# A change to a kernel

A Trainium2 kernel in Tile for eight cores. Each change is traced through the code before it is run; then its result is given, and at the end why.

## The inputs

From the reference program:

~~~python
kernel_name = 'mk_xattn_ffn_d1_seqx_r4_258176'
~~~

The reference program's inputs, by name, type and shape, before any split over the cores:

~~~text
x: bfloat16 [32, 100, 256]
ctx_1024: bfloat16 [32, 361, 256]
L0_xattn_Wq: bfloat16 [256, 256]
L0_xattn_bq: bfloat16 [256]
L0_xattn_Wk: bfloat16 [256, 256]
L0_xattn_bk: bfloat16 [256]
L0_xattn_Wv: bfloat16 [256, 256]
L0_xattn_bv: bfloat16 [256]
L0_xattn_gamma: bfloat16 [256]
L0_xattn_beta: bfloat16 [256]
L0_ffn_ln_g: bfloat16 [256]
L0_ffn_ln_b: bfloat16 [256]
L0_ffn_rW: bfloat16 [256, 8]
L0_ffn_rb: bfloat16 [8]
L0_ffn_W1: bfloat16 [8, 256, 512]
L0_ffn_b1: bfloat16 [8, 512]
L0_ffn_W2: bfloat16 [8, 512, 256]
L0_ffn_b2: bfloat16 [8, 256]
~~~

## The kernel

This version passes the check below.

~~~python
from concourse import mybir
import concourse.bass as bass
from concourse.libnrt import (
    PhysicalAddress,
    get_dma_mask_from_physical,
    logical_to_physical_core_id,
)
F = mybir.ActivationFunctionType
A = mybir.AluOpType
X = mybir.AxisListType.X
BF = mybir.dt.bfloat16
F32 = mybir.dt.float32
I32 = mybir.dt.int32
EPS = 1e-5
NB, SQ, SK, D, H, DH, E, HF = 4, 100, 361, 256, 16, 16, 8, 512
T = NB * SQ
KW = 368
CORES = ("core_a", "core_b", "hbm")
def input_shard_spec():
    return {"x": (CORES, None, None), "ctx_1024": (CORES, None, None)}
def rows(t):
    return t[:].flatten_outer_dims()
def to_rank0(arm):
    rank = arm.logical % 8
    dst = logical_to_physical_core_id(arm.logical - rank, arm.node_id_4 & 1, trn_type="TRN2")
    pa = PhysicalAddress.from_phys(dst)
    assert pa.rid == arm.pa.rid
    masks = []
    for r in range(1, 8):
        src = logical_to_physical_core_id(arm.logical - rank + r, arm.node_id_4 & 1, trn_type="TRN2")
        masks.append(get_dma_mask_from_physical(src, dst))
    incs = sum(bin(m).count("1") for m in masks)
    return rank, pa, masks[rank - 1] if rank else 0, incs
def kernel(tc, ins, outs):
    nc = tc.nc
    with (
        tc.sbuf_pool(name="const", bufs=1) as cp,
        tc.sbuf_pool(name="work", bufs=2) as wk,
        tc.psum_pool(name="ps_st", bufs=2) as ps_st,
        tc.psum_pool(name="ps_mm", bufs=3) as ps_mm,
        tc.psum_pool(name="ps_av", bufs=1) as ps_av,
        tc.manual_schedule(engines={mybir.EngineType.Pool, mybir.EngineType.PE, mybir.EngineType.DVE, mybir.EngineType.Activation, mybir.EngineType.SP}),
    ):
        fast_path(tc, nc, ins, outs, cp, wk, ps_st, ps_mm, ps_av)
def fast_path(tc, nc, ins, outs, cp, wk, ps_st, ps_mm, ps_av):
    x = cp.tile([128, NB, D], BF, name="x")
    xin = rows(ins["x"])
    for b in range(NB):
        n = 4 if b < NB - 1 else 3
        nc.sync.dma_start(out=x[0:32 * n, b, :], in_=bass.AP(tensor=xin.tensor, offset=b * SQ * D, ap=[[25 * D, n], [D, 32], [1, D]]))
    nc.scalar.dma_start(out=x[96:121, NB - 1, :], in_=xin[NB * SQ - 25:NB * SQ, :])
    nc.scalar.dma_start(out=x[121:128, NB - 1, :], in_=xin[0:7, :])
    wn = {}
    for n in ("k", "q", "v"):
        wn[n] = cp.tile([128, 2, D], BF, name="wn" + n)
        nc.scalar.dma_start(out=wn[n][:], in_=ins["L0_xattn_W" + n][:].rearrange("(c p) i -> p c i", p=128))
    cT = [cp.tile([128, 2, KW], BF, name=f"cT{b}") for b in range(NB)]
    starts = [0, SK, 2 * SK, NB * SK - KW]
    ctx = rows(ins["ctx_1024"])
    for b in range(NB):
        nc.sync.dma_start_transpose(out=cT[b][:], in_=ctx[starts[b]:starts[b] + KW, :])
    ones = cp.tile([128, 128], BF, name="ones")
    nc.gpsimd.memset(ones[:], 1.0)
    ident = cp.tile([128, 128], BF, name="ident")
    nc.gpsimd.affine_select(out=ident[:], in_=ones[:], pattern=[[-1, 128]], compare_op=A.is_equal, fill=0.0, base=0, channel_multiplier=1)
    sel = cp.tile([128, 4, 25], BF, name="sel")
    nc.gpsimd.tensor_copy(sel[:], ident[:].rearrange("p (g r) -> p g r", r=32)[:, :, 0:25])
    mh = cp.tile([128, 2 * NB], F32, name="mh")
    nc.gpsimd.memset(mh[:], -0.5)
    mi = cp.tile([128, 4], I32, name="mi")
    nc.gpsimd.iota(mi[:], pattern=[[-16, 4]], base=64, channel_multiplier=1)
    vr = cp.tile([38, 128], BF, name="vr")
    nc.scalar.dma_start(out=vr[32:34, :], in_=ins["L0_xattn_bq"][:].rearrange("(c p) -> c p", p=128))
    nc.scalar.dma_start(out=vr[34:36, :], in_=ins["L0_ffn_ln_g"][:].rearrange("(c p) -> c p", p=128))
    nc.scalar.dma_start(out=vr[36:38, :], in_=ins["L0_ffn_ln_b"][:].rearrange("(c p) -> c p", p=128))
    nc.scalar.dma_start(out=vr[0:32, :], in_=ins["L0_ffn_b1"][:].rearrange("e (c p) -> (e c) p", p=128))
    mi2 = cp.tile([128, 4], I32, name="mi2")
    nc.vector.tensor_scalar(mi2[:], mi[:], 63, None, A.bitwise_and)
    mask = cp.tile([128, 4], F32, name="mask")
    nc.vector.tensor_scalar(mask[:], mi2[:], 16.0, None, A.is_lt)
    mv1 = cp.tile([128, NB, 2], F32, name="mv1")
    rs1 = cp.tile([128, NB], F32, name="rs1")
    dec = cp.tile([128, NB, D], BF, name="dec")
    def ln1(lo, hi):
        for b in range(lo, hi):
            st = wk.tile([128, 6], F32, name="bst")
            nc.vector.bn_stats(st[:], x[:, b, :])
            nc.vector.bn_aggr(mv1[:, b, :], st[:])
        ve1 = wk.tile([128, NB], F32, name="ve1")
        nc.vector.tensor_scalar(ve1[:, lo:hi], mv1[:, lo:hi, 1], EPS, None, A.add)
        nc.gpsimd.tensor_tensor(rs1[:, lo:hi], ve1[:, lo:hi], mh[:, lo:hi], A.pow)
        for b in range(lo, hi):
            nc.vector.tensor_scalar(dec[:, b, :], x[:, b, :], mv1[:, b, 0:1], rs1[:, b:b + 1], A.subtract, A.mult)
    ln1(0, 1)
    bv = cp.tile([128, D], BF, name="bv")
    gam = cp.tile([128, D], BF, name="gam")
    bet = cp.tile([128, D], BF, name="bet")
    rb = cp.tile([SQ, E], BF, name="rb")
    for t, n in ((bv, "L0_xattn_bv"), (bet, "L0_xattn_beta"), (gam, "L0_xattn_gamma"), (rb, "L0_ffn_rb")):
        nc.sync.dma_start(out=t[:], in_=ins[n][:].partition_broadcast(t.shape[0]))
    rW = cp.tile([128, 2, E], BF, name="rW")
    nc.sync.dma_start(out=rW[:], in_=ins["L0_ffn_rW"][:].rearrange("(c p) e -> p c e", p=128))
    b2 = cp.tile([E, D], BF, name="b2")
    nc.sync.dma_start(out=b2[:], in_=ins["L0_ffn_b2"][:, :])
    w1 = [cp.tile([128, 4, 2, HF], BF, name=f"w1{h}") for h in range(2)]
    w2 = [cp.tile([128, 4, 4, D], BF, name=f"w2{h}") for h in range(2)]
    for h in range(2):
        es = slice(4 * h, 4 * h + 4)
        nc.sync.dma_start(out=w1[h][:], in_=ins["L0_ffn_W1"][es].rearrange("e (c p) f -> p e c f", p=128))
        nc.sync.dma_start(out=w2[h][:], in_=ins["L0_ffn_W2"][es].rearrange("e (c p) f -> p e c f", p=128))
    wT = {}
    def wtrans(n, eng):
        wT[n] = cp.tile([128, 2, D], BF, name="wT" + n)
        p = ps_mm.tile([128, 2, D], BF, name="mm")
        for i in range(2):
            for o in range(2):
                nc.tensor.transpose(p[:, i, 128 * o:128 * o + 128], wn[n][:, o, 128 * i:128 * i + 128], ident[:])
        eng(wT[n][:], p[:])
    wtrans("k", nc.scalar.copy)
    vps = ps_mm.tile([128, 38], BF, name="mm")
    nc.tensor.transpose(vps[:], vr[:], ident[0:38, 0:38])
    vT = cp.tile([128, 38], F32, name="vT")
    nc.vector.tensor_copy(vT[:], vps[:])
    b1c = lambda e, c: vT[:, 4 * e + c:4 * e + c + 1]
    bqc = lambda c: vT[:, 32 + c:33 + c]
    lgc = lambda c: vT[:, 34 + c:35 + c]
    lbc = lambda c: vT[:, 36 + c:37 + c]
    wtrans("q", nc.scalar.copy)
    kT = [cp.tile([128, 2, KW], BF, name=f"kT{b}") for b in range(NB)]
    va = [cp.tile([128, 3, H, 32], BF, name=f"va{b}") for b in range(NB)]
    for b in range(NB):
        nc.gpsimd.memset(va[b][:, :, :, DH:32], 0.0)
        nc.gpsimd.memset(va[b][:, :, :, DH:DH + 1], 1.0)
    unit = cp.tile([1, 4, 32], BF, name="unit")
    nc.gpsimd.memset(unit[:], 0.0)
    nc.gpsimd.memset(unit[:, :, DH:DH + 1], 1.0)
    NP = 8
    pts = [cp.tile([128, 3 * 800], BF, name=f"pt{i}") for i in range(NP)]
    io8 = cp.tile([SQ, E], F32, name="io8")
    io8i = cp.tile([SQ, E], I32, name="io8i")
    nc.gpsimd.iota(io8i[:], pattern=[[1, E]], base=0, channel_multiplier=0)
    nc.gpsimd.tensor_copy(io8[:], io8i[:])
    ee = cp.tile([SQ, NB], F32, name="ee")
    nc.gpsimd.memset(ee[:], 2.718281828459045)
    zz = cp.tile([E, 400], BF, name="zz")
    nc.gpsimd.memset(zz[:], 0.0)
    qm = [cp.tile([128, 2, 4, 100 * n], BF, name=f"qm{i}") for i, n in enumerate((1, 3))]
    def qproj(i):
        lo, hi = ((0, 1), (1, 4))[i]
        n = 100 * (hi - lo)
        dps = ps_mm.tile([128, 2, 512], BF, name="mm")
        for b in range(lo, hi):
            for c in range(2):
                nc.tensor.transpose(dps[:, c, (b - lo) * 128:(b - lo + 1) * 128], dec[:, b, 128 * c:128 * c + 128], ident[:])
        dT = cp.tile([128, 2, n], BF, name=f"dT{i}")
        for c in range(2):
            nc.vector.tensor_copy(dT[:, c, :].rearrange("p (g r) -> p g r", r=25), dps[:, c, 0:128 * (hi - lo)].rearrange("p (g r) -> p g r", r=32)[:, :, 0:25])
        for o in range(2):
            qps = ps_mm.tile([128, n], F32, name="mm")
            for c in range(2):
                nc.tensor.matmul(qps[:], wT["q"][:, c, 128 * o:128 * o + 128], dT[:, c, :], start=c == 0, stop=c == 1)
            qs = wk.tile([128, n], BF, name=f"qs{i}")
            nc.scalar.activation(qs[:], qps[:], F.Identity, bias=bqc(o))
            for m in range(4):
                nc.vector.tensor_scalar(qm[i][:, o, m, :], qs[:], mask[:, m:m + 1], None, A.mult)
    def qmask(b, r, o):
        return qm[0][r, o, :, :] if b == 0 else qm[1][r, o, :, (b - 1) * SQ:b * SQ]
    xb = cp.tile([128, NB, D], F32, name="xb")
    x1 = cp.tile([128, NB, D], F32, name="x1")
    mv2 = cp.tile([128, NB, 2], F32, name="mv2")
    mv3 = cp.tile([128, NB, 2], F32, name="mv3")
    rcd = cp.tile([128, NB, H], F32, name="rcd")
    s0 = cp.tile([128, NB, D], BF, name="s0")
    lg = cp.tile([SQ, NB, E], F32, name="lg")
    zT = [cp.tile([128, 2, 2 * SQ], BF, name=f"zT{g}") for g in range(2)]
    def kproj(b):
        for o in range(2):
            kps = ps_mm.tile([128, KW], F32, name="mm")
            for c in range(2):
                nc.tensor.matmul(kps[:], wT["k"][:, c, 128 * o:128 * o + 128], cT[b][:, c, :], start=c == 0, stop=c == 1)
            if b == 0:
                nc.scalar.copy(kT[b][:, o, :], kps[:])
            else:
                nc.vector.tensor_copy(kT[b][:, o, :], kps[:])
    def vproj(b):
        for c3 in range(3):
            vps = ps_mm.tile([128, D], F32, name="mm")
            for c in range(2):
                nc.tensor.matmul(vps[:], cT[b][:, c, 120 * c3:120 * c3 + 128], wT["v"][:, c, :], start=c == 0, stop=c == 1)
            nc.vector.tensor_tensor(va[b][:, c3, :, 0:DH], vps[:].rearrange("p (h d) -> p h d", h=H), bv[:].rearrange("p (h d) -> p h d", h=H), A.add)
        if b == NB - 1:
            nc.gpsimd.memset(va[b][0:KW - SK, 0, :, :], 0.0)
    def krows(b, c3):
        return 120 if c3 < 2 else (121 if b < NB - 1 else 128)
    def scores(b, o):
        pt = pts[(2 * b + o) % NP]
        for c3 in range(3):
            st = ps_st.tile([128, 2, 512], F32, name="st")
            for j in range(2):
                r = slice(64 * j, 64 * j + 64)
                nc.tensor.matmul(st[:, j, 0:400], kT[b][r, o, 120 * c3:120 * c3 + 128], qmask(b, r, o), start=True, stop=True)
            nc.scalar.activation(pt[:, 800 * c3:800 * c3 + 800].rearrange("p (j n) -> p j n", j=2), st[:, :, 0:400], F.Exp)
    def values(b, o, avp):
        pt = pts[(2 * b + o) % NP]
        if o == 0:
            nc.tensor.matmul(avp[:, 4 * SQ:512], unit[:].rearrange("p g c -> p (g c)"), ones[0:1, 0:512 - 4 * SQ], start=True, stop=True)
        for m in range(4):
            for c3 in range(3):
                k = krows(b, c3)
                for j in range(2):
                    g = 2 * o + j
                    c = 800 * c3 + 400 * j + 100 * m
                    nc.tensor.matmul(avp[32 * g:32 * g + 32, SQ * m:SQ * m + SQ], va[b][0:k, c3, 4 * g + m, :], pt[0:k, c:c + SQ], start=c3 == 0, stop=c3 == 2)
    def post(b):
        g, gb = divmod(b, 2)
        avp = avs[b]
        nc.gpsimd.tensor_tensor(xb[:, b, :], x[:, b, :], bet[:], A.add)
        tp = wk.tile([128, H, 32], F32, name="tp")
        nc.vector.transpose(out=tp[:], in_=avp[:].rearrange("p (r j) -> p j r", j=H))
        nc.vector.reciprocal(rcd[:, b, :], tp[:, :, DH])
        yield
        z = wk.tile([128, D], F32, name="z")
        nc.vector.tensor_tensor(z[:].rearrange("q (h d) -> q h d", h=H), tp[:, :, 0:DH], rcd[:, b, :].unsqueeze(2).to_broadcast([128, H, DH]), A.mult)
        r = wk.tile([128, D], F32, name="r")
        nc.vector.tensor_tensor(r[:], z[:], dec[:, b, :], A.add)
        st = wk.tile([128, 6], F32, name="bst")
        nc.vector.bn_stats(st[:], r[:])
        nc.vector.bn_aggr(mv2[:, b, :], st[:])
        ve = wk.tile([128, 1], F32, name="ve")
        nc.vector.tensor_scalar(ve[:], mv2[:, b, 1:2], EPS, None, A.add)
        rs = wk.tile([128, 1], F32, name="rs")
        nc.gpsimd.tensor_tensor(rs[:], ve[:], mh[:, 0:1], A.pow)
        yield
        n = wk.tile([128, D], F32, name="n")
        nc.vector.scalar_tensor_tensor(n[:], r[:], mv2[:, b, 0:1], gam[:], A.subtract, A.mult)
        nc.vector.scalar_tensor_tensor(x1[:, b, :], n[:], rs[:], xb[:, b, :], A.mult, A.add)
        yield
        st = wk.tile([128, 6], F32, name="bst")
        nc.vector.bn_stats(st[:], x1[:, b, :])
        nc.vector.bn_aggr(mv3[:, b, :], st[:])
        ve = wk.tile([128, 2], F32, name="ve3")
        nc.vector.tensor_scalar(ve[:, 0:1], mv3[:, b, 1:2], EPS, None, A.add)
        nc.vector.tensor_scalar(ve[:, 1:2], mv3[:, b, 1:2], 1.0 + EPS, EPS * EPS, A.mult, A.add)
        rs3 = wk.tile([128, 2], F32, name="rs3")
        nc.gpsimd.tensor_tensor(rs3[:], ve[:], mh[:, 0:2], A.pow)
        yield
        zn = wk.tile([128, D], BF, name="zn")
        nc.vector.tensor_scalar(zn[:], x1[:, b, :], mv3[:, b, 0:1], rs3[:, 1:2], A.subtract, A.mult)
        y = wk.tile([128, D], F32, name="y")
        nc.gpsimd.tensor_scalar(y[:], x1[:, b, :], mv3[:, b, 0:1], rs3[:, 0:1], A.subtract, A.mult)
        nc.gpsimd.tensor_tensor(s0[:, b, :], y[:], x1[:, b, :], A.add)
        yield
        zps = ps_mm.tile([128, 2, 128], BF, name="mm")
        for c in range(2):
            nc.tensor.transpose(zps[:, c, :], zn[:, 128 * c:128 * c + 128], ident[:])
        for c in range(2):
            nc.vector.tensor_scalar(zT[g][:, c, gb * SQ:(gb + 1) * SQ].rearrange("p (g r) -> p g r", r=25), zps[:, c, :].rearrange("p (g r) -> p g r", r=32)[:, :, 0:25], lgc(c), lbc(c), A.mult, A.add)
        yield
        lps = ps_mm.tile([SQ, E], F32, name="mm")
        for c in range(2):
            nc.tensor.matmul(lps[:], zT[g][:, c, gb * SQ:(gb + 1) * SQ], rW[:, c, :], start=c == 0, stop=c == 1)
        nc.vector.tensor_tensor(lg[:, b, :], lps[:], rb[:], A.add)
    wb = [cp.tile([128, 2, E, SQ], BF, name=f"wb{g}") for g in range(2)]
    wrT = [cp.tile([E, 2 * SQ], BF, name=f"wrT{g}") for g in range(2)]
    def route(g):
        bs = slice(2 * g, 2 * g + 2)
        m8 = wk.tile([SQ, 2, 8], F32, name="m8")
        ix = wk.tile([SQ, 2, 8], mybir.dt.uint32, name="ix")
        for i in range(2):
            nc.vector.max(m8[:, i, :], lg[:, 2 * g + i, :])
            nc.vector.max_index(ix[:, i, :], m8[:, i, :], lg[:, 2 * g + i, :])
        dl = wk.tile([SQ, 2], F32, name="dl")
        nc.vector.tensor_tensor(dl[:], m8[:, :, 1], m8[:, :, 0], A.subtract)
        e2 = wk.tile([SQ, 2], F32, name="e2")
        nc.gpsimd.tensor_tensor(e2[:], ee[:, 0:2], dl[:], A.pow)
        yield
        ixf = wk.tile([SQ, 2, 2], F32, name="ixf")
        nc.vector.tensor_copy(ixf[:], ix[:, :, 0:2])
        oh = wk.tile([SQ, 2, 2, E], F32, name="oh")
        for k in range(2):
            nc.vector.tensor_tensor(oh[:, k], io8[:].unsqueeze(1).to_broadcast([SQ, 2, E]), ixf[:, :, k:k + 1].to_broadcast([SQ, 2, E]), A.is_equal)
        dn = wk.tile([SQ, 2], F32, name="dn")
        nc.vector.tensor_scalar(dn[:], e2[:], 1.0, 1e-8, A.add, A.max)
        wt = wk.tile([SQ, 2, 2], F32, name="wt")
        nc.vector.reciprocal(wt[:, :, 0], dn[:])
        nc.vector.tensor_tensor(wt[:, :, 1], wt[:, :, 0], e2[:], A.mult)
        for k in range(2):
            nc.vector.tensor_tensor(oh[:, k], oh[:, k], wt[:, :, k:k + 1].to_broadcast([SQ, 2, E]), A.mult)
        wrt = wk.tile([SQ, 2, E], BF, name="wrt")
        nc.vector.tensor_tensor(wrt[:], oh[:, 0], oh[:, 1], A.add)
        yield
        wps = ps_mm.tile([E, 2, SQ], BF, name="mm")
        for i in range(2):
            nc.tensor.transpose(wps[:, i, :], wrt[:, i, :], ident[0:SQ, 0:SQ])
        nc.vector.tensor_copy(wrT[g][:], wps[:].rearrange("e b t -> e (b t)"))
        for i in range(2):
            yield
            for eh in range(2):
                wps = ps_mm.tile([128, 4, SQ], F32, name="mm")
                for e in range(4):
                    ex = 4 * eh + e
                    nc.tensor.matmul(wps[:, e, :], wrt[:, i, ex:ex + 1].to_broadcast([SQ, 128]), ident[0:SQ, 0:SQ], start=True, stop=True)
                (nc.scalar.copy if g == 0 else nc.vector.tensor_copy)(wb[g][:, i, 4 * eh:4 * eh + 4, :], wps[:])
    mine = [cp.tile([SQ, 2, D], BF, name=f"mine{g}") for g in range(2)]
    N = 2 * SQ
    def ffn(g):
        acc = ps_mm.tile([128, 2, N], F32, name="mm")
        nc.tensor.matmul(acc[:], zz[:, 0:128], zz[:], start=True, stop=False, skip_group_check=True)
        for o in range(2):
            nc.tensor.matmul(acc[:, o, :], b2[:, 128 * o:128 * o + 128], wrT[g][:], start=False, stop=False, skip_group_check=True)
        for e in range(E):
            yield
            hp = ps_st.tile([128, 2, 512], F32, name="st")
            hid = wk.tile([128, 4, N], BF, name="hid")
            for f in range(4):
                for c in range(2):
                    nc.tensor.matmul(hp[:, f // 2, N * (f % 2):N * (f % 2) + N], w1[e // 4][:, e % 4, c, 128 * f:128 * f + 128], zT[g][:, c, :], start=c == 0, stop=c == 1)
            for f in range(4):
                nc.scalar.activation(hid[:, f, :], hp[:, f // 2, N * (f % 2):N * (f % 2) + N], F.Gelu, bias=b1c(e, f))
            hw = wk.tile([128, 4, N], BF, name="hw")
            nc.vector.tensor_tensor(hw[:].rearrange("p f (b t) -> p f b t", b=2), hid[:].rearrange("p f (b t) -> p f b t", b=2), wb[g][:, :, e, :].unsqueeze(1).to_broadcast([128, 4, 2, SQ]), A.mult)
            for o in range(2):
                for f in range(4):
                    last = e == E - 1 and f == 3
                    nc.tensor.matmul(acc[:, o, :], w2[e // 4][:, e % 4, f, 128 * o:128 * o + 128], hw[:, f, :], start=False, stop=last, skip_group_check=True)
        yield
        oT = wk.tile([128, 2, N], BF, name="oT")
        nc.vector.tensor_copy(oT[:], acc[:])
        fps = ps_mm.tile([SQ, 2, D], F32, name="mm")
        for i in range(2):
            nc.tensor.matmul(fps[:, i, :], sel[:].rearrange("p g r -> p (g r)"), s0[:, 2 * g + i, :], start=True, stop=False)
            for o in range(2):
                nc.tensor.matmul(fps[:, i, 128 * o:128 * o + 128], oT[:, o, i * SQ:(i + 1) * SQ], ident[:], start=False, stop=o == 1)
        nc.vector.tensor_copy(mine[g][:], fps[:])
    every = [cp.tile([SQ, 8, 2 * D], BF, name=f"every{g}") for g in range(2)]
    out_v = outs[0][:].rearrange("(r g b) q d -> g q r b d", r=8, g=2)
    def exchange():
        with tc.collective(replica_groups=[list(range(8))], shared_outs=[e[:] for e in every], sems=2) as cc:
            for arm in tc.SwitchCoreId([mybir.EngineType.Pool, mybir.EngineType.SP], n=512):
                rank, pa, mask_, incs = to_rank0(arm)
                for g in range(2):
                    if rank:
                        cc.remote_dma(every[g][:, rank, :], mine[g][:].rearrange("q b d -> q (b d)"), remote_sem=cc.sems[g], pid=pa.pnc, routing_id=pa.rid, dma_engine_mask=mask_)
                    else:
                        nc.sync.dma_start(out=out_v[g][:, 0], in_=mine[g][:])
                if rank == 0:
                    cc.wait_entry_barrier(synchronizes=[])
                    for g in range(2):
                        cc.wait_inc(cc.sems[g], incs, acquire=[every[g][:, 1:8, :]])
                        for b in range(2):
                            nc.sync.dma_start(out=out_v[g][:, 1:8, b], in_=every[g][:, 1:8, b * D:(b + 1) * D])
    def run(*gens):
        for gen in gens:
            for _ in gen:
                pass
    def mix(main, side, every_=1):
        n = 0
        for _ in main:
            n += 1
            if n % every_ == 0:
                next(side, None)
    def chain2(gen):
        while True:
            for _ in range(3):
                next(gen, None)
            yield
    def chain(*gens):
        for gen in gens:
            yield from gen
            yield
    avs = {}
    def av(b):
        avs[b] = ps_av.tile([128, 512], F32, name="av")
        values(b, 0, avs[b])
        yield
        values(b, 1, avs[b])
        yield
    qproj(0)
    kproj(0)
    scores(0, 0)
    ln1(1, 4)
    scores(0, 1)
    kproj(1)
    qproj(1)
    wtrans("v", nc.vector.tensor_copy)
    scores(1, 0)
    vproj(0)
    run(av(0))
    scores(1, 1)
    kproj(2)
    vproj(1)
    scores(2, 0)
    p0 = post(0)
    next(p0)
    run(av(1))
    scores(2, 1)
    kproj(3)
    run(p0)
    scores(3, 0)
    vproj(2)
    scores(3, 1)
    vproj(3)
    run(post(1), route(0))
    rest = chain(av(2), post(2), av(3), post(3), route(1))
    mix(ffn(0), chain2(rest))
    run(rest)
    run(ffn(1))
    exchange()
~~~

## The check

Each version is built for the chip and then run in the instruction-level simulator with its race detector on. The run must end, and the outputs must be finite and agree with the reference within bounds. A version can fail by a data race, a semaphore race, a deadlock, NaN or inf, wrong values, a read of memory that it has not written, or a refusal by the build. The simulator fills memory that was never written with NaN and refuses most reads of bytes that still belong to an earlier tile. Tile gives a tile its slot at its first write; tiles of one tag take their slots in the order in which the code first writes them, while other ready work may be reordered; a deadlock over slots is found when the kernel is built.

## Change 1, to the kernel above

~~~diff
--- before.py
+++ after.py
@@ -1,3 +1,4 @@
+import itertools
 from concourse import mybir
 import concourse.bass as bass
 from concourse.libnrt import (
@@ -155,14 +156,19 @@
         dT = cp.tile([128, 2, n], BF, name=f"dT{i}")
         for c in range(2):
             nc.vector.tensor_copy(dT[:, c, :].rearrange("p (g r) -> p g r", r=25), dps[:, c, 0:128 * (hi - lo)].rearrange("p (g r) -> p g r", r=32)[:, :, 0:25])
+        yield
         for o in range(2):
             qps = ps_mm.tile([128, n], F32, name="mm")
             for c in range(2):
                 nc.tensor.matmul(qps[:], wT["q"][:, c, 128 * o:128 * o + 128], dT[:, c, :], start=c == 0, stop=c == 1)
             qs = wk.tile([128, n], BF, name=f"qs{i}")
-            nc.scalar.activation(qs[:], qps[:], F.Identity, bias=bqc(o))
+            if i == 0:
+                nc.scalar.activation(qs[:], qps[:], F.Identity, bias=bqc(o))
+            else:
+                nc.vector.tensor_scalar(qs[:], qps[:], bqc(o), None, A.add)
             for m in range(4):
                 nc.vector.tensor_scalar(qm[i][:, o, m, :], qs[:], mask[:, m:m + 1], None, A.mult)
+            yield
     def qmask(b, r, o):
         return qm[0][r, o, :, :] if b == 0 else qm[1][r, o, :, (b - 1) * SQ:b * SQ]
     xb = cp.tile([128, NB, D], F32, name="xb")
@@ -182,28 +188,32 @@
                 nc.scalar.copy(kT[b][:, o, :], kps[:])
             else:
                 nc.vector.tensor_copy(kT[b][:, o, :], kps[:])
+            yield
     def vproj(b):
         for c3 in range(3):
             vps = ps_mm.tile([128, D], F32, name="mm")
             for c in range(2):
                 nc.tensor.matmul(vps[:], cT[b][:, c, 120 * c3:120 * c3 + 128], wT["v"][:, c, :], start=c == 0, stop=c == 1)
             nc.vector.tensor_tensor(va[b][:, c3, :, 0:DH], vps[:].rearrange("p (h d) -> p h d", h=H), bv[:].rearrange("p (h d) -> p h d", h=H), A.add)
-        if b == NB - 1:
-            nc.gpsimd.memset(va[b][0:KW - SK, 0, :, :], 0.0)
+            if c3 == 0 and b == NB - 1:
+                nc.gpsimd.memset(va[b][0:KW - SK, 0, :, :], 0.0)
+            yield
     def krows(b, c3):
         return 120 if c3 < 2 else (121 if b < NB - 1 else 128)
-    def scores(b, o):
-        pt = pts[(2 * b + o) % NP]
-        for c3 in range(3):
-            st = ps_st.tile([128, 2, 512], F32, name="st")
-            for j in range(2):
-                r = slice(64 * j, 64 * j + 64)
-                nc.tensor.matmul(st[:, j, 0:400], kT[b][r, o, 120 * c3:120 * c3 + 128], qmask(b, r, o), start=True, stop=True)
-            nc.scalar.activation(pt[:, 800 * c3:800 * c3 + 800].rearrange("p (j n) -> p j n", j=2), st[:, :, 0:400], F.Exp)
-    def values(b, o, avp):
-        pt = pts[(2 * b + o) % NP]
+    def score(i):
+        b, o, c3 = i // 6, i // 3 % 2, i % 3
+        pt = pts[2 * b + o]
+        st = ps_st.tile([128, 2, 512], F32, name="st")
+        for j in range(2):
+            r = slice(64 * j, 64 * j + 64)
+            nc.tensor.matmul(st[:, j, 0:400], kT[b][r, o, 120 * c3:120 * c3 + 128], qmask(b, r, o), start=True, stop=True)
+        nc.scalar.activation(pt[:, 800 * c3:800 * c3 + 800].rearrange("p (j n) -> p j n", j=2), st[:, :, 0:400], F.Exp)
+    avs, tps = {}, {}
+    def values(b, o):
         if o == 0:
-            nc.tensor.matmul(avp[:, 4 * SQ:512], unit[:].rearrange("p g c -> p (g c)"), ones[0:1, 0:512 - 4 * SQ], start=True, stop=True)
+            avs[b] = ps_av.tile([128, 512], F32, name="av")
+            nc.tensor.matmul(avs[b][:, 4 * SQ:512], unit[:].rearrange("p g c -> p (g c)"), ones[0:1, 0:512 - 4 * SQ], start=True, stop=True)
+        avp, pt = avs[b], pts[2 * b + o]
         for m in range(4):
             for c3 in range(3):
                 k = krows(b, c3)
@@ -211,13 +221,16 @@
                     g = 2 * o + j
                     c = 800 * c3 + 400 * j + 100 * m
                     nc.tensor.matmul(avp[32 * g:32 * g + 32, SQ * m:SQ * m + SQ], va[b][0:k, c3, 4 * g + m, :], pt[0:k, c:c + SQ], start=c3 == 0, stop=c3 == 2)
+            if m % 2:
+                yield
+        if o:
+            tp = tps[b] = wk.tile([128, H, 32], F32, name="tp")
+            nc.vector.transpose(out=tp[:], in_=avp[:].rearrange("p (r j) -> p j r", j=H))
+            nc.vector.reciprocal(rcd[:, b, :], tp[:, :, DH])
     def post(b):
         g, gb = divmod(b, 2)
-        avp = avs[b]
+        tp = tps[b]
         nc.gpsimd.tensor_tensor(xb[:, b, :], x[:, b, :], bet[:], A.add)
-        tp = wk.tile([128, H, 32], F32, name="tp")
-        nc.vector.transpose(out=tp[:], in_=avp[:].rearrange("p (r j) -> p j r", j=H))
-        nc.vector.reciprocal(rcd[:, b, :], tp[:, :, DH])
         yield
         z = wk.tile([128, D], F32, name="z")
         nc.vector.tensor_tensor(z[:].rearrange("q (h d) -> q h d", h=H), tp[:, :, 0:DH], rcd[:, b, :].unsqueeze(2).to_broadcast([128, H, DH]), A.mult)
@@ -303,29 +316,32 @@
                 (nc.scalar.copy if g == 0 else nc.vector.tensor_copy)(wb[g][:, i, 4 * eh:4 * eh + 4, :], wps[:])
     mine = [cp.tile([SQ, 2, D], BF, name=f"mine{g}") for g in range(2)]
     N = 2 * SQ
-    def ffn(g):
-        acc = ps_mm.tile([128, 2, N], F32, name="mm")
-        nc.tensor.matmul(acc[:], zz[:, 0:128], zz[:], start=True, stop=False, skip_group_check=True)
-        for o in range(2):
-            nc.tensor.matmul(acc[:, o, :], b2[:, 128 * o:128 * o + 128], wrT[g][:], start=False, stop=False, skip_group_check=True)
-        for e in range(E):
-            yield
-            hp = ps_st.tile([128, 2, 512], F32, name="st")
-            hid = wk.tile([128, 4, N], BF, name="hid")
-            for f in range(4):
-                for c in range(2):
-                    nc.tensor.matmul(hp[:, f // 2, N * (f % 2):N * (f % 2) + N], w1[e // 4][:, e % 4, c, 128 * f:128 * f + 128], zT[g][:, c, :], start=c == 0, stop=c == 1)
-            for f in range(4):
-                nc.scalar.activation(hid[:, f, :], hp[:, f // 2, N * (f % 2):N * (f % 2) + N], F.Gelu, bias=b1c(e, f))
-            hw = wk.tile([128, 4, N], BF, name="hw")
-            nc.vector.tensor_tensor(hw[:].rearrange("p f (b t) -> p f b t", b=2), hid[:].rearrange("p f (b t) -> p f b t", b=2), wb[g][:, :, e, :].unsqueeze(1).to_broadcast([128, 4, 2, SQ]), A.mult)
+    accs, hids = {}, {}
+    def up(k):
+        g, e = divmod(k, E)
+        hp = ps_st.tile([128, 2, 512], F32, name="st")
+        hid = wk.tile([128, 4, N], BF, name="hid")
+        for f in range(4):
+            for c in range(2):
+                nc.tensor.matmul(hp[:, f // 2, N * (f % 2):N * (f % 2) + N], w1[e // 4][:, e % 4, c, 128 * f:128 * f + 128], zT[g][:, c, :], start=c == 0, stop=c == 1)
+            nc.scalar.activation(hid[:, f, :], hp[:, f // 2, N * (f % 2):N * (f % 2) + N], F.Gelu, bias=b1c(e, f))
+        hids[k] = hid
+    def down(k):
+        g, e = divmod(k, E)
+        if e == 0:
+            accs[g] = ps_mm.tile([128, 2, N], F32, name="mm")
+            nc.tensor.matmul(accs[g][:], zz[:, 0:128], zz[:], start=True, stop=False, skip_group_check=True)
             for o in range(2):
-                for f in range(4):
-                    last = e == E - 1 and f == 3
-                    nc.tensor.matmul(acc[:, o, :], w2[e // 4][:, e % 4, f, 128 * o:128 * o + 128], hw[:, f, :], start=False, stop=last, skip_group_check=True)
-        yield
+                nc.tensor.matmul(accs[g][:, o, :], b2[:, 128 * o:128 * o + 128], wrT[g][:], start=False, stop=False, skip_group_check=True)
+        hw = wk.tile([128, 4, N], BF, name="hw")
+        nc.vector.tensor_tensor(hw[:].rearrange("p f (b t) -> p f b t", b=2), hids[k][:].rearrange("p f (b t) -> p f b t", b=2), wb[g][:, :, e, :].unsqueeze(1).to_broadcast([128, 4, 2, SQ]), A.mult)
+        for f in range(4):
+            for o in range(2):
+                nc.tensor.matmul(accs[g][:, o, :], w2[e // 4][:, e % 4, f, 128 * o:128 * o + 128], hw[:, f, :], start=False, stop=e == E - 1 and f == 3, skip_group_check=True)
+    def finish(g):
         oT = wk.tile([128, 2, N], BF, name="oT")
-        nc.vector.tensor_copy(oT[:], acc[:])
+        nc.vector.tensor_copy(oT[:], accs[g][:])
+        yield
         fps = ps_mm.tile([SQ, 2, D], F32, name="mm")
         for i in range(2):
             nc.tensor.matmul(fps[:, i, :], sel[:].rearrange("p g r -> p (g r)"), s0[:, 2 * g + i, :], start=True, stop=False)
@@ -353,56 +369,44 @@
         for gen in gens:
             for _ in gen:
                 pass
-    def mix(main, side, every_=1):
+    def vtrans():
+        wtrans("v", nc.vector.tensor_copy)
+        ln1(1, 4)
+        yield
+    run(qproj(0), kproj(0))
+    side = [(0, vtrans()), (0, qproj(1)), (0, kproj(1)), (0, vproj(0)), (4, values(0, 0)), (0, vproj(1)), (7, values(0, 1)), (0, kproj(2)), (10, values(1, 0)),
+            (0, vproj(2)), (13, values(1, 1)), (0, kproj(3)), (16, values(2, 0)), (0, vproj(3)), (19, values(2, 1))]
+    units = (lo for lo, gen in side for _ in itertools.chain([0], gen))
+    chains = (0 for gen in (post(0), post(1)) for _ in gen)
+    need = next(units, 99)
+    for i in range(24):
+        score(i)
         n = 0
-        for _ in main:
+        while n < 3 and need <= i:
+            need = next(units, 99)
             n += 1
-            if n % every_ == 0:
-                next(side, None)
-    def chain2(gen):
-        while True:
-            for _ in range(3):
-                next(gen, None)
-            yield
-    def chain(*gens):
-        for gen in gens:
-            yield from gen
-            yield
-    avs = {}
-    def av(b):
-        avs[b] = ps_av.tile([128, 512], F32, name="av")
-        values(b, 0, avs[b])
-        yield
-        values(b, 1, avs[b])
-        yield
-    qproj(0)
-    kproj(0)
-    scores(0, 0)
-    ln1(1, 4)
-    scores(0, 1)
-    kproj(1)
-    qproj(1)
-    wtrans("v", nc.vector.tensor_copy)
-    scores(1, 0)
-    vproj(0)
-    run(av(0))
-    scores(1, 1)
-    kproj(2)
-    vproj(1)
-    scores(2, 0)
-    p0 = post(0)
-    next(p0)
-    run(av(1))
-    scores(2, 1)
-    kproj(3)
-    run(p0)
-    scores(3, 0)
-    vproj(2)
-    scores(3, 1)
-    vproj(3)
-    run(post(1), route(0))
-    rest = chain(av(2), post(2), av(3), post(3), route(1))
-    mix(ffn(0), chain2(rest))
-    run(rest)
-    run(ffn(1))
+        if i >= 9:
+            next(chains, None)
+    run(units)
+    up(0)
+    run(chains)
+    r0 = route(0)
+    next(r0)
+    up(1)
+    run(r0)
+    late = (0 for gen in (values(3, 0), post(2), values(3, 1), post(3), route(1)) for _ in gen)
+    for k in range(2 * E):
+        if k == E - 1:
+            run(late)
+        if 1 < k + 1 < 2 * E:
+            up(k + 1)
+        for _ in range(4):
+            next(late, None)
+        down(k)
+        if k == E:
+            f0 = finish(0)
+            next(f0)
+        if k == E + 1:
+            run(f0)
+    run(finish(1))
     exchange()
~~~

### Trace

1. Hunks, in order.
- An `itertools` import.
- `qproj` gains three yields; for i=1 the bias add moves from ScalarE to `nc.vector.tensor_scalar(qs[:], qps[:], bqc(o), None, A.add)`.
- `kproj` and `vproj` yield per part; the `va[3]` memset moves after `c3 == 0`.
- `scores` becomes `score(i)`, one `st` tile each.
- `values` takes over the first write of the `av` tile and, after o=1, the `tp` transpose and `rcd`.
- `post` reads `tps[b]`.
- `ffn` splits into `up`, `down` and `finish` (tags `st`, `hid`, `mm`, `hw`, `oT`).
- The driver is replaced by `units`, `chains` and `late`. `exchange` is untouched.

2. Driver mechanics. `need = next(units, 99)` first returns 0 through the `[0]` in the chain and runs nothing. A generator with y yields then takes y+1 nexts, the last running its tail and handing over the next `lo`. Cumulative nexts:
- vtrans 1-2, qproj(1) 3-6, kproj(1) 7-9, vproj(0) 10-13
- values(0,0) 14-16, vproj(1) 17-20, values(0,1) 21-23, kproj(2) 24-26
- values(1,0) 27-29, vproj(2) 30-33, values(1,1) 34-36, kproj(3) 37-39
- values(2,0) 40-42, vproj(3) 43-46, values(2,1) 47-49

3. Trips, three nexts at most.
- i=0: 1-3. i=1: 4-6. i=2: 7-9. i=3: 10-12. i=4: 13-15. i=5: 16-18.
- i=6: 19-20, stopped by need=7. i=7: 21-23. i=8: 24-26. i=9: none.
- i=10: 27-29. i=11: 30-32. i=12: 33. i=13: 34-36. i=14: 37-39. i=15: none.
- i=16: 40-42. i=17: 43-45. i=18: 46. i=19: 47-49, after which need is 99.

4. Does any score read `kT` or `qm` too early? score(0) follows `run(qproj(0), kproj(0))`. score(6) needs `kT[1]` and `qm[1]`, traced by i=2. score(12) needs `kT[2]`, written at nexts 24-25, i=8. score(18) needs `kT[3]`, written at 37-38, i=14. All writers precede.

5. Does `values` read `pts` or `va` too early? values(0,0) starts at next 14, i=4, after scores 0-2 and after vproj(0) at 10-12. values(0,1) at i=7 needs scores 3-5. values(1,0) at i=10 needs scores 6-8 and vproj(1), done at 19. values(1,1) at i=13 needs scores 9-11. values(2,0) at i=16 needs scores 12-14 and vproj(2). values(2,1) at i=19 needs scores 15-17. values(3,*) come after the loop, after vproj(3). `wT["v"]` and the remaining `dec` rows come from next 1, ahead of qproj(1) and vproj(0). No early read is found.

6. `av` has one slot. `avs[1]` is first written at next 27, and the transpose reading `avs[0]` is in the tail at 23. `avs[2]` at 40 follows 36; `avs[3]` in `late` follows 49. The release always precedes the next demand in program order.

7. `tp` has two slots and now lives from `values` into `post`. tps[0], tps[1], tps[2] are written at i=7, 13, 19. `chains` begins at i=9: post(0) has six yields, so its z read is at i=10 and its tail at i=15, where post(1) also starts; post(1) reads z at i=16 and ends at i=21. So tps[2] finds tps[0] finished. tps[3] comes during k=2 (step 10), after both tps[1] and tps[2] were last read.

8. FFN entry. `up(0)` needs both halves of `zT[0]`, written by post(0) at i=14 and post(1) at i=20. `route(0)` reads `lg` 0 and 1, complete at i=21. `run(r0)` writes `wrT[0]` and `wb[0]` before `down(0)`.

9. `hid`, two slots. Both `up(0)` and `up(1)` precede the loop, and `1 < k + 1` skips a repeat at k=0. At k=1, `up(2)` takes the slot of hids[0], whose reader was traced in `down(0)`. At k=7, `up(8)` follows `down(6)`. At k=15 no `up` is issued. No slot cycle arises.

10. `late` yields 2+6+2+6+4 = 20 times. Four per trip: k=0 runs values(3,0) and two parts of post(2); k=1 the next four; k=2 the tail, values(3,1) with its transpose, and post(3) to its z read; k=3 finishes post(3)'s yields; k=4 starts route(1); k=5 runs its tail. `up(8)` at k=7 reads `zT[1]`, and `down(8)` reads `wrT[1]` and `wb[1]`: all written.

11. `mm`, three slots. accs[0] stays live through k=0..8 while the other tiles are each written and drained inside one part. `down(8)` takes accs[1] while accs[0] is live, with `late` spent, so one slot remains. `next(f0)` copies accs[0] right after, and `fps` at k=9 finds space. Banks: st 2x2, mm 3, av 1, eight in all.

12. In `up`, the Gelu of f=0 reads `hp[:, 0, 0:200]` just before the matmuls of f=1 write `hp[:, 0, 200:400]`: one bank, two engines. The Trainium skill's PSUM page says a TensorE write against a ScalarE read on one bank and quadrant is an error even at disjoint columns. Is that pair ordered? Tile's bank tracker serializes two engines on one bank of a tensor, so the f=1 matmuls wait for that Gelu; the cost is time. The f=1 `start` clears written-bits, but the f=0 group has already stopped, so its data stands.

13. `down` swaps f and o. Each `accs[g][:, o, :]` is 200 columns in a bank opened once by the `zz` matmul over all 400, and everything later has start=False, so both halves accumulate. In `values`, the groups of one 32-partition quadrant remain sequential; the `unit` matmul is still first.

14. New operands. The DVE add reads fp32 PSUM with the fp32 `[128,1]` scalar `vT` and writes bf16 SBUF, which the Trainium skill's VectorE page permits. The moved memset touches chunk 0 of `va[3]` after that chunk's DVE write; chunks 1 and 2 are separate bytes, and values(3,0) comes later. SBUF gains no tile.

15. Weighing: every read follows its writer and every reused slot follows its last reader, so neither an unwritten read nor a slot deadlock appears. The riskiest access is the Gelu/matmul bank sharing in `up`, closed by the same-tensor bank dependency on `hp`. The forecast is a pass.

Verdict before the run: it passes the check (chance of passing: 90 in 100).

### Result

The version passed the check.

## Why change 1 passed

A near version deadlocked:

~~~text
concourse.bass_interp.DeadlockException: Deadlock detected!
Tile av_465 (needed by I-466, InstMatmult from kernel.py::214) is waiting for a slot of tag 'av' (without tag= or offset=, a tile's tag is its name) of pool 'ps_av' (bufs=1); all of that tag's slots are held by av_379.
If the tiles on a line above must be live at the same time, raise bufs= for their tag or give some of them another tag.
Core 0, ins I-467, InstMatmult from kernel.py::222 deadlocked waiting for instruction I-466, InstMatmult from kernel.py::214 to start in instruction I-467
[cut]
~~~

From that version to this one:

~~~diff
--- before.py
+++ after.py
@@ -1,2 +1,3 @@
+import itertools
 from concourse import mybir
 import concourse.bass as bass
@@ -208,5 +209,5 @@
             nc.tensor.matmul(st[:, j, 0:400], kT[b][r, o, 120 * c3:120 * c3 + 128], qmask(b, r, o), start=True, stop=True)
         nc.scalar.activation(pt[:, 800 * c3:800 * c3 + 800].rearrange("p (j n) -> p j n", j=2), st[:, :, 0:400], F.Exp)
-    avs = {}
+    avs, tps = {}, {}
     def values(b, o):
         if o == 0:
@@ -223,11 +224,12 @@
             if m % 2:
                 yield
+        if o:
+            tp = tps[b] = wk.tile([128, H, 32], F32, name="tp")
+            nc.vector.transpose(out=tp[:], in_=avp[:].rearrange("p (r j) -> p j r", j=H))
+            nc.vector.reciprocal(rcd[:, b, :], tp[:, :, DH])
     def post(b):
         g, gb = divmod(b, 2)
-        avp = avs[b]
+        tp = tps[b]
         nc.gpsimd.tensor_tensor(xb[:, b, :], x[:, b, :], bet[:], A.add)
-        tp = wk.tile([128, H, 32], F32, name="tp")
-        nc.vector.transpose(out=tp[:], in_=avp[:].rearrange("p (r j) -> p j r", j=H))
-        nc.vector.reciprocal(rcd[:, b, :], tp[:, :, DH])
         yield
         z = wk.tile([128, D], F32, name="z")
@@ -373,14 +375,16 @@
         yield
     run(qproj(0), kproj(0))
-    side = [vtrans(), vproj(0), qproj(1), kproj(1), values(0, 0), vproj(1), values(0, 1), kproj(2), values(1, 0), vproj(2), values(1, 1),
-            kproj(3), values(2, 0), vproj(3), values(2, 1)]
-    counts = [1, 2, 2, 2, 2, 2, 2, 2, 2, 2, 2, 2, 2, 2, 2, 2, 2, 2, 2, 2, 2, 2, 2, 2]
-    units = (0 for gen in side for _ in gen)
+    side = [(0, vtrans()), (0, qproj(1)), (0, kproj(1)), (0, vproj(0)), (4, values(0, 0)), (0, vproj(1)), (7, values(0, 1)), (0, kproj(2)), (10, values(1, 0)),
+            (0, vproj(2)), (13, values(1, 1)), (0, kproj(3)), (16, values(2, 0)), (0, vproj(3)), (19, values(2, 1))]
+    units = (lo for lo, gen in side for _ in itertools.chain([0], gen))
     chains = (0 for gen in (post(0), post(1)) for _ in gen)
+    need = next(units, 99)
     for i in range(24):
         score(i)
-        for _ in range(counts[i]):
-            next(units, None)
-        if i >= 11:
+        n = 0
+        while n < 3 and need <= i:
+            need = next(units, 99)
+            n += 1
+        if i >= 9:
             next(chains, None)
     run(units)
~~~

The place most easily broken is the `av` tag: `ps_av` has `bufs=1`, so the next batch's first matmul needs the previous tile's last reader issued without waiting on it. Here the reader, `nc.vector.transpose(out=tp[:], in_=avp[:]...)`, sits in the tail of `values(b, 1)`. For b=0 that is next 23 (i=7). `avs[1]` is first written at next 27 (i=10); the same order holds for 36 before 40.

In the near version the transpose opened `post(b)`, which `chains` started only from `i >= 11`, while its `counts` (1, then 2 a trip) reach the first part of `values(1, 0)`, next 19, at i=9. The message says `av_465`, needed by I-466, waits while `av_379` holds every `av` slot; line 214 of that version is the `unit` matmul, the first write of an `av` tile. Counting instructions and tiles together, the code traces 86 from the `avs[0]` tile to the `avs[1]` tile, as 465 - 379 does, so these are `avs[1]` and `avs[0]`. The transpose stood later in the DVE order, behind work such as the first `vproj(2)` add (next 21, i=10) that needs matmuls queued behind I-466.

The rule comes from the message and the one-slot pool; Tile frees a slot after all its accessors. The kernel before change 1 kept that order with `next(p0)` before `run(av(1))`. The other edits of the driver without the moved transpose: not run. By trace, `chains` from `i >= 9` would put a transpose that opens `post(0)` at i=9, also ahead of next 27 at i=10, so the runs do not say which of the two edits alone was enough.

On a chip. No chip run of this version is shown, and a pass in the simulator leaves that open.

The trace in hindsight. The forecast was right. Step 6 decided it: transpose tails at 23, 36 and 49 precede the first writes of `avs[1]`, `avs[2]` and `avs[3]`. One detail of step 1 is false: `values` already held the `unit` matmul, the first write of the `av` tile, before the change, and what it took over is the `tile()` call; nothing later rests on that. Recounting gives the same trips, 49 unit nexts, 20 `late` yields and eight PSUM banks. The pass agrees that `av`, `tp`, `hid` and `mm` do not cycle. It does not by itself show step 12's order: that Gelu and matmul touch disjoint columns, and nothing shown says that the check tests for a bank collision. Step 12 rests on Tile's bank tracking, which is documented, not guessed.

To carry over. When a hand-written interleave feeds a one-slot PSUM tag, count trips to check that the old tile's last reader is traced before the next tile's first write, not in a generator that starts later.
